# A change to a kernel

A Trainium2 kernel in raw Bass. Each change is traced through the code before it is run; then its result is given, and at the end why.

## The inputs

The reference program's inputs, by name, type and shape:

~~~text
x: float32 [8, 64, 512]
ctx_1024: float32 [8, 1601, 256]
L0_xattn_Wq: float32 [512, 2048]
L0_xattn_Wk: float32 [256, 2048]
L0_xattn_Wv: float32 [256, 2048]
L0_xattn_Wo: float32 [2048, 512]
L0_xattn_gq: float32 [128]
L0_xattn_gk: float32 [128]
L0_attn_w_attn: float32 [512, 1536]
L0_attn_b_attn: float32 [1536]
L0_attn_w_proj: float32 [512, 512]
L0_attn_b_proj: float32 [512]
L0_ffn_w_gate_up: float32 [4096, 512]
L0_ffn_w_proj: float32 [512, 2048]
~~~

## The kernel

This version passes the check below. Parts that the changes do not touch are left out, as marked.

~~~python
from contextlib import ExitStack
import concourse.bass as bass
import numpy as np
from concourse import mybir
F32 = mybir.dt.float32
F32R = mybir.dt.float32r
BF16 = mybir.dt.bfloat16
ALU = mybir.AluOpType
ACT = mybir.ActivationFunctionType
AX_X = mybir.AxisListType.X
P = 128
BANK = 512
# ... lines 13 to 23 left out
def products(pe, dst, l_hi, l_lo, r_hi, r_lo, first, last):
    pe.matmul(dst, l_hi, r_hi, start=first, stop=False)
    pe.matmul(dst, l_hi, r_lo, start=False, stop=False)
    return pe.matmul(dst, l_lo, r_hi, start=False, stop=last)
def low_part(dve, lo, src, hi):
    return dve.tensor_tensor(lo, src, hi.bitcast(F32), ALU.subtract)
def perceiver_block(nc, x, ctx, ctxT, wq, wk, wkT, wv, wo, gq, gk, w_attn, b_qk, b_v, w_proj, b_proj,
                    wguT, wpT, out):
    B, TQ, DM = x.shape
    TK, CD = ctx.shape[1], ctx.shape[2]
    HD = gq.shape[0]
    H = wq.shape[1] // HD
    NT = B * TQ
    MT = NT // P
    KD = DM // P
    KC = CD // P
    HQ = H * TQ
    GH = BANK // HD
    NG = H // GH
# ... lines 43 to 46 left out
    FT = FF // P
    NJ = FF // BANK
    NQK = 2 * DM // P
# ... lines 50 to 53 left out
    with ExitStack() as whole:
        def sem(name):
            return whole.enter_context(nc.semaphore(name))
        ps = whole.enter_context(nc.psum_tensor("ps", [P, 8 * BANK], F32))
        def bank(i, n=1):
            return ps[:, i * BANK:(i + n) * BANK]
        qk_dram = nc.dram_tensor("qk_scratch", [B, P, KC * HQ], F32, kind="Internal").ap()
        pc_dram = nc.dram_tensor("pc_scratch", [B, P, KC * HQ], F32, kind="Internal").ap()
# ... lines 62 to 76 left out
        wk_hi = keys.take("wk_hi", [P, KC, H * HD], F32R)
        wk_lo = keys.take("wk_lo", [P, KC, H * HD], F32R)
# ... lines 79 to 82 left out
        k_sum = keys.take("k_sum", [P, 2, H])
        k_mean = keys.take("k_mean", [P, 2, H])
        k_log = keys.take("k_log", [P, H])
        k_step = keys.take("k_step", [P, H])
        k_rstd = keys.take("k_rstd", [P, 2, H])
# ... lines 88 to 104 left out
        folded = work.take("folded", [P, KC, B, GH, TQ])
# ... lines 106 to 143 left out
        pc_raw0 = over.take("pc_raw0", [P, B, KC, GH * TQ])
        pc_raw1 = over.take("pc_raw1", [P, B, KC, GH * TQ])
# ... lines 146 to 152 left out
        pc_hi = value_work.take("pc_hi", [P, NH3, KC, B, TQ], F32R)
        pc_lo = value_work.take("pc_lo", [P, NH3, KC, B, TQ], F32R)
# ... lines 155 to 159 left out
        wa_hi = attn_weights.take("wa_hi", [P, 2, KD, BANK], F32R)
        wa_lo = attn_weights.take("wa_lo", [P, 2, KD, BANK], F32R)
# ... lines 162 to 166 left out
        qkT = work.take("qkT", [P, NQK, NT])
# ... lines 168 to 173 left out
        bias_qk = work.take("bias_qk", [P, NQK])
        mask = work.take("mask", [P, TQ])
        mask_b = work.take("mask_b", [P, TQ])
        sc = work.take("sc", [P, 2, SH, TQ])
# ... lines 178 to 231 left out
        ln_hi, ln_lo = sem("ln_hi"), sem("ln_lo")
# ... lines 233 to 265 left out
        value_mm, oT_hi_done, oT_lo_done, wo_mm = (
            sem("value_mm"), sem("oT_hi_done"), sem("oT_lo_done"), sem("wo_mm"))
# ... lines 268 to 272 left out
        mask_done = sem("mask_done")
        x1_done = sem("x1_done")
        qk_mm, qk_biased = sem("qk_mm"), sem("qk_biased")
        v_mm, v_biased = sem("v_mm"), sem("v_biased")
        causal_mm, causal_scaled, causal_max, causal_shift, causal_exped = (
            sem("causal_mm"), sem("causal_scaled"), sem("causal_max"), sem("causal_shift"), sem("causal_exped"))
# ... lines 279 to 287 left out
        down_mm, ssq_mm, h_var, h_rstd_done, y_done = (
            sem("down_mm"), sem("ssq_mm"), sem("h_var"), sem("h_rstd_done"), sem("y_done"))
        out_stored = [sem(f"out_stored{m}") for m in range(MT)]
        def max_count(s):
            return tiles[s][0] * (TT - 1) + max(tiles[s][1], 1)
        sum_count = max_count
        def evacuations(b, part=None):
            before = KC * min(b, B - 2) + NG * max(b - (B - 2), 0)
            if part is not None:
                return before + part + 1
            return before + (KC if b < B - 2 else NG)
        def fold_free(pe, j):
            if j >= 3:
                gc, h = divmod(j - 3, GH)
                if h == 0:
                    pe.wait_ge(fold_dve, gc + 1)
                else:
                    pe.wait_ge(fold_act, 3 * gc + h)
        WIDEN_EARLY = ("POOL", "ACT", "POOL", "POOL")
        WIDEN_LATE = ("DVE", "POOL", "ACT", "POOL")
        widen_order = [0, 1]
        for f in range(FT):
            j, fc = f // 4, f % 4
            if fc == 0:
                widen_order.append(3 * j + 2)
            elif fc < 3 and j + 1 < NJ:
                widen_order.append(3 * (j + 1) + fc - 1)
        def widen_done(pe, blk):
            i = widen_order.index(blk)
            late = max(i - 1, 0)
            pe.wait_ge(wide_act, i + 1)
            pe.wait_ge(wide_pool, 3 * min(i + 1, 2) + 2 * late)
            if late:
                pe.wait_ge(wide_dve, late)
        GATE_BANKS, UP_BANKS = (0, 6), (1, 7)
        Q_BANKS, T_BANKS, F_BANKS = (7, 0, 1), (2, 3), (4, 5, 6)
        NQT = NG * MT
        WK_STEPS = (1, 3, 5, 7, 8, 10, 11, 13)
        S_BANK, AV_BANK, LAST_AV_BANK, O_BANK = 2, 4, 0, 4
        SUM_BANKS = (2, 4)
# ... lines 328 to 334 stand in the diff
        def pe_program(pe):
            for m in range(MT):
                if m == 0:
                    pe.wait_ge(consts, 3)
                if m >= 2:
                    pe.wait_ge(ln_lo, m - 1)
                pe.wait_ge(ln_norm, m + 1)
                for k in range(KD):
                    t = pe.transpose(bank(m % 2)[:, k * P:(k + 1) * P], q_n[:, m % 2, k * P:(k + 1) * P], ident[:])
                t.then_inc(ln_turned, 1)
            folds = 0
            def fold(g, c):
                nonlocal folds
                if c == 0:
                    pe.wait_ge(qT_lo_done, MT * (g + 1))
                pe.wait_ge(wkT_lo_done, KC * g + c + 1)
                half = slice(c * P, (c + 1) * P)
                for h in range(GH):
                    fold_free(pe, folds)
                    products(pe, bank(F_BANKS[folds % 3]), wkT_hi[:, h, half], wkT_lo[:, h, half],
                             qT_hi[:, g % 2, h], qT_lo[:, g % 2, h], True, True).then_inc(fold_mm, 1)
                    folds += 1
            free = {0: (q_normed, 14), 1: (q_normed, 15)}
            def key_bank(s, g):
                kb, cols, i = g % 2, slice(g * BANK, (g + 1) * BANK), s % 4
                if g == 0:
                    pe.wait_ge(cT_lo_done, s + 1)
                if s == 0 and g == 0:
                    pe.wait_ge(wk_lo_done, KC * NG)
                pe.wait_ge(*free[kb])
                for k in range(KC):
                    done = products(pe, bank(kb), cT_hi[:, i, k], cT_lo[:, i, k],
                                    wk_hi[:, k, cols], wk_lo[:, k, cols], k == 0, k == KC - 1)
                done.then_inc(keys_mm, 1)
                free[kb] = (k_squared, NG * s + g + 1)
            for n in range(NQT + 3):
                g, m = divmod(n, MT)
                if n < NQT:
                    cols = slice(m * P, (m + 1) * P)
                    if g == 0:
# ... lines 375 to 379 left out
                    for k in range(KD):
                        if m == 0:
                            pe.wait_ge(wq_lo_done, KD * g + k + 1)
                        done = products(pe, bank(Q_BANKS[n % 3]), xT_hi[:, k, cols], xT_lo[:, k, cols],
                                        wq_hi[:, g % 2, k], wq_lo[:, g % 2, k], k == 0, k == KD - 1)
                    done.then_inc(q_mm, 1)
# ... lines 386 to 403 left out
            def scores(s, half):
                b, t, n = tiles[s]
                i, hh = s % 4, slice(half * BANK, (half + 1) * BANK)
                if half == 0:
# ... lines 408 to 413 left out
                for k in range(KC):
                    done = products(pe, bank(S_BANK + half), cT_hi[:, i, k], cT_lo[:, i, k],
                                    fq_hi[:, b % 2, k, hh], fq_lo[:, b % 2, k, hh], k == 0, k == KC - 1)
                if half == 1:
                    done.then_inc(scores_mm, 1)
            def weighted_context(v, c2):
# ... lines 420 to 425 left out
                elif t == 0 and b == B - 1 and c2 == 0:
                    pe.wait_ge(k_squared, NG * N)
                elif t == 0 and b == B - 1:
                    pe.wait_ge(sum_refined, 2 * (B - 2) + 1)
                first = AV_BANK if b < B - 1 else LAST_AV_BANK
                cc = slice(c2 * P, (c2 + 1) * P)
                for half in range(2):
                    hh = slice(half * BANK, (half + 1) * BANK)
                    done = products(pe, bank(first + c2 * 2 + half), cn_hi[0:n, v % 2, cc], cn_lo[0:n, v % 2, cc],
                                    p_hi[0:n, v % 2, hh], p_lo[0:n, v % 2, hh], t == 0, t == TT - 1)
                done.then_inc(av_mm, 1)
            def denominators(b):
# ... lines 438 to 444 left out
                for half in range(2):
                    hh, dst = slice(half * BANK, (half + 1) * BANK), bank(SUM_BANKS[b - (B - 2)] + half)
                    pe.matmul(dst, ones[:], run_sum_hi[:, hh], start=True, stop=False)
                    done = pe.matmul(dst, ones[:], run_sum_lo[:, hh], start=False, stop=True)
                done.then_inc(sum_spread, 1)
            for s in range(N + LAG_AV):
# ... lines 451 to 463 left out
                        denominators(B - 1)
                if s == 0:
                    for c in range(KC):
                        fold(NG - 1, c)
                if s == 1:
                    for half in range(2):
                        scores(0, half)
            for head in range(H + 1):
                if head < H:
                    i = head % NH3
                    pe.wait_ge(wv_lo_done, head + 1)
                    pe.wait_ge(pc_lo_done, KC * (head + 1))
                    if head < 2:
                        pe.wait_ge(evacuated, evacuations(B - 1))
                    else:
                        pe.wait_ge(oT_lo_done, head - 1)
                    for k in range(KC):
                        sums_hi, sums_lo = (pc[:, i, k].rearrange("p b q -> p (b q)") for pc in (pc_hi, pc_lo))
                        done = products(pe, bank(head % 2), wv_hi[:, i, k], wv_lo[:, i, k], sums_hi, sums_lo,
                                        k == 0, k == KC - 1)
                    done.then_inc(value_mm, 1)
                heads = [head - 1] if 1 <= head < H - 1 else [H - 2, H - 1] if head == H else []
                if heads:
                    pe.wait_ge(oT_lo_done, heads[-1] + 1)
                    pe.wait_ge(wo_lo_done, heads[-1] + 1)
                for m in range(MT if heads else 0):
                    cols = slice(m * P, (m + 1) * P)
                    for hd in heads:
                        done = products(pe, bank(O_BANK + m), oT_hi[:, hd % 2, cols], oT_lo[:, hd % 2, cols],
                                        wo_hi[:, hd % NH3], wo_lo[:, hd % NH3], hd == 0, hd == H - 1)
                    if head == H:
                        done.then_inc(o_done, 1)
                    elif m == MT - 1:
                        done.then_inc(wo_mm, 1)
            def y_turn(m):
                pe.wait_ge(ln_norm, MT + m + 1)
                if m >= 2:
                    pe.wait_ge(ln_lo, MT + m - 1)
                for k in range(KD):
# ... lines 503 to 535 stand in the diff
                    done = products(pe, bank(bk), yT_hi[:, k, cols], yT_lo[:, k, cols], wa_hi[:, 0, k], wa_lo[:, 0, k],
# ... lines 537 to 544 stand in the diff
                for j in range(HPB):
                    for r in range(4):
                        rows = slice(r * SD, (r + 1) * SD)
                        for half in range(2):
                            tk = slice(m * P + half * TQ, m * P + (half + 1) * TQ)
                            dst = ps[half * TQ:(half + 1) * TQ, r * BANK + j * TQ:r * BANK + (j + 1) * TQ]
                            done = pe.matmul(dst, qkT[rows, j, tk], qkT[rows, NQK // 2 + j, tk], start=True, stop=True)
                done.then_inc(causal_mm, 1)
            def attend(m):
                for step in range(5):
                    if step < 4:
                        g, tb = step, 4 + step % 2
                        if step == 0:
                            pe.wait_ge(diag_top, m + 1)
                            pe.wait_ge(diag_low, m + 1)
                        if m == 0 and step < 2:
                            pe.wait_ge(qk_biased, 2 * NQK)
                        else:
                            pe.wait_ge(pT_copied, 4 * m + step - 1)
                        for h in range(4):
                            t = pe.transpose(bank(tb)[:, h * P:(h + 1) * P], p_diag[:, m % 2, 4 * g + h, :], ident[:])
                        t.then_inc(pT_turned, 1)
                    if step >= 1:
                        g = step - 1
                        pe.wait_ge(pT_copied, 4 * m + g + 1)
                        if g == 0:
                            pe.wait_ge(v_biased, MT)
                            if m > 0:
                                pe.wait_ge(aT_lo_done, m)
                        for h in range(4):
                            head = 4 * g + h
                            done = pe.matmul(
                                ps[h * SD:(h + 1) * SD, 6 * BANK + g * P:6 * BANK + (g + 1) * P],
                                v_nat[:, m, head * SD:(head + 1) * SD], pT[:, g, h * P:(h + 1) * P],
                                start=True, stop=True)
                        done.then_inc(attend_mm, 1)
            def output(m):
                cols = slice(m * P, (m + 1) * P)
                pe.wait_ge(aT_lo_done, m + 1)
                if m == 0:
                    pe.wait_ge(wa_lo_done, 4 * KD)
                    pe.wait_ge(v_biased, MT)
                else:
                    pe.wait_ge(x2_done, m)
                for k in range(KD):
                    done = products(pe, bank(7), aT_hi[:, k, cols], aT_lo[:, k, cols], wa_hi[:, 1, k], wa_lo[:, 1, k],
                                    k == 0, k == KD - 1)
                done.then_inc(proj_mm, 1)
            def z_turn(m):
                pe.wait_ge(ln_norm, 2 * MT + m + 1)
                if m == 0:
                    pe.wait_ge(causal_scaled, 4 * MT)
                if m >= 2:
                    pe.wait_ge(ln_lo, 2 * MT + m - 1)
                for k in range(KD):
                    t = pe.transpose(bank(2 + m % 2)[:, k * P:(k + 1) * P], normed[:, m % 2, k * P:(k + 1) * P],
                                     ident[:])
                t.then_inc(ln_turned, 1)
            y_turn(0)
            y_turn(1)
            for j in range(NQK // 2):
                qk_chunk(0, j)
            y_turn(2)
# ... lines 608 to 624 stand in the diff
                if m >= 2:
                    z_turn(m - 2)
            output(MT - 1)
            def gate_or_up(f, up, m0, m1):
                bk, blk = (UP_BANKS if up else GATE_BANKS)[f % 2], 3 * (f // 4) + up
                ws, toks = slice(f % 4 * P, (f % 4 + 1) * P), slice(m0 * P, m1 * P)
                if f % 4 == 0:
                    widen_done(pe, blk)
                if f == 0 and m0 == 0:
                    if up:
                        pe.wait_ge(causal_scaled, 4 * MT)
                    pe.wait_ge(ln_lo, 2 * MT + 2)
                if f == 0 and m0 == 2:
                    pe.wait_ge(ln_lo, 2 * MT + MT)
                if f == 1:
                    if up:
                        pe.wait_ge(x2_done, MT)
                    else:
                        pe.wait_ge(aT_lo_done, MT)
                if f >= 2:
                    if up:
                        pe.wait_ge(h_done, f - 1)
                    else:
                        pe.wait_ge(silu_done, f - 1)
                for k in range(KD):
                    pe.matmul(bank(bk)[:, toks], wt[:, blk, k, ws], zT_hi[:, k, toks], start=k == 0, stop=False)
                    done = pe.matmul(bank(bk)[:, toks], wt[:, blk, k, ws], zT_lo[:, k, toks],
                                     start=False, stop=k == KD - 1)
                if m1 == MT:
                    done.then_inc(up_mm if up else gate_mm, 1)
            def down(f):
                pe.wait_ge(h_lo_done, f + 1)
                if f % 4 == 0:
                    widen_done(pe, 3 * (f // 4) + 2)
                for m in range(MT):
                    cols = slice(m * P, (m + 1) * P)
                    dst, w = bank(2 + m), wt[:, 3 * (f // 4) + 2, f % 4]
                    if f == 0:
                        if m < 2:
                            pe.wait_ge(ln_lo, 2 * MT + MT)
                        else:
                            pe.wait_ge(pT_copied, 4 * MT)
                    pe.matmul(dst, hT_hi[:, f % 2, cols], w, start=f == 0, stop=False)
                    done = pe.matmul(dst, hT_lo[:, f % 2, cols], w, start=False, stop=f == FT - 1)
                    if m == MT - 1 or f == FT - 1:
                        done.then_inc(down_mm, 1)
# ... lines 671 to 681 left out
            for m in range(MT):
                done = pe.matmul(bank(7)[:, m:m + 1], sq_sum[:, m * P:(m + 1) * P], ones_col[:], start=True, stop=True)
            done.then_inc(ssq_mm, 1)
            down(FT - 1)
        def dve_program(dve):
            def stats(m, first, r):
                i = r * MT + m
                dve.wait_ge(*first)
# ... lines 690 to 694 left out
            def norm(m, dst, r):
                dve.wait_ge(ln_rstd, r * MT + m + 1)
                dve.tensor_scalar(dst, resid[:, m, :], stat[:, m, 6:7], stat[:, m, 7:8],
                                  ALU.subtract, ALU.mult).then_inc(ln_norm, 1)
            def low_turned(m, bk, hi, lo, r):
                cols = slice(m * P, (m + 1) * P)
                dve.wait_ge(ln_hi, r * MT + m + 1)
                low_part(dve, lo[:, :, cols], bank(bk).rearrange("p (k t) -> p k t", k=KD),
# ... lines 703 to 706 left out
            def low_wkT(g, c):
                half = slice(c * P, (c + 1) * P)
                dve.wait_ge(wkT_hi_done, KC * g + c + 1)
                low_part(dve, wkT_lo[:, :, half], wkT_raw[:, g % 2, :, half],
                         wkT_hi[:, :, half]).then_inc(wkT_lo_done, 1)
# ... lines 712 to 743 left out
            for n in range(NQT + 3):
# ... lines 745 to 778 left out
                if n in WK_STEPS:
                    low_wk(WK_STEPS.index(n))
# ... lines 781 to 813 left out
            def scale_scores(s):
# ... lines 815 to 820 left out
                dve.tensor_tensor(
                    ring_slot(s).rearrange("p (h q) -> p h q", h=H),
                    bank(S_BANK, 2)[0:n].rearrange("p (h q) -> p h q", h=H),
                    k_rstd[0:n, s % 2].unsqueeze(2).broadcast_to([n, H, TQ]), ALU.mult).then_inc(scaled, 1)
# ... lines 825 to 873 left out
            def evacuate(b):
# ... lines 875 to 879 left out
                else:
                    dve.wait_ge(av_mm, KC * TT * (b + 1))
                    for g in range(NG):
                        cols = slice(g * width, (g + 1) * width)
                        to = slice((g - 2) * width, (g - 1) * width) if b == B - 1 else cols
                        dst = pc_raw[g][:, b] if g < 2 else pc_out[:, :, to]
                        dve.tensor_tensor(
                            dst, bank(AV_BANK if b < B - 1 else LAST_AV_BANK, 4).rearrange("p (c n) -> p c n", c=KC)[:, :, cols],
                            recip[:, cols].unsqueeze(1).broadcast_to([P, KC, width]), ALU.mult).then_inc(evacuated, 1)
            def ternary_round(i):
                first = 5 * i
                dve.wait_ge(w_groups, i + 1)
                dve.tensor_scalar(w_scale[:], bank(S_BANK), 1.0 / GROUP, 1e-8, ALU.mult, ALU.max).then_inc(w_steps, 1)
                dve.wait_ge(w_steps, first + 1)
# ... lines 894 to 897 left out
                dve.wait_ge(w_steps, first + 2)
                dve.tensor_tensor(w_q[:], w_q[:], w_scale[:], ALU.mult).then_inc(w_steps, 1)
                dve.wait_ge(w_steps, first + 3)
                dve.tensor_tensor(w_q[:], w_q[:], w_abs[:], ALU.subtract).then_inc(w_steps, 1)
                dve.wait_ge(w_steps, first + 4)
                dve.tensor_tensor(w_q[:], w_q[:], w_abs[:], ALU.add).then_inc(w_steps, 1)
                dve.wait_ge(w_steps, first + 5)
# ... lines 905 to 914 left out
            for s in range(N + LAG_AV):
# ... lines 916 to 947 left out
                if s < N and tiles[s][0] + 1 < B and tiles[s][1] in FQ_STEPS:
                    low_fq(tiles[s][0] + 1, FQ_STEPS.index(tiles[s][1]))
                if s in piece_at:
                    ternary_round(piece_at[s])
                if s + 2 < N and tiles[s][1] == 0:
                    low_cT(s + 2)
                if ends:
                    sum_refine(tiles[v][0])
                if s < N:
                    key_mean(s)
                if num:
                    low_cn(u)
                if s == N + 3:
                    for head in range(NH3):
                        low_head_weights(head)
            def low_pc(head):
                g, h, i = head // GH, head % GH, head % NH3
                qs = slice(h * TQ, (h + 1) * TQ)
                for k in range(KC):
                    dve.wait_ge(pc_hi_done, KC * head + k + 1)
                    low_part(dve, pc_lo[:, i, k], pc_raw[g % 2][:, :, k, qs], pc_hi[:, i, k]).then_inc(pc_lo_done, 1)
            def low_wa(n, k):
                i = [(0, 0), (1, 0), (0, 1), (1, 1), (0, 2), (1, 2), (0, 3), (1, 3)].index((n, k)) \
                    if n < 2 else n * KD + k
                dve.wait_ge(wa_hi_done, i + 1)
                low_part(dve, wa_lo[:, n % 2, k], wa_raw[n][:, k], wa_hi[:, n % 2, k]).then_inc(wa_lo_done, 1)
            evacuate(B - 1)
            low_pc(0)
            low_pc(1)
            for head in range(H):
                dve.wait_ge(oT_hi_done, head + 1)
                low_part(dve, oT_lo[:, head % 2], bank(head % 2), oT_hi[:, head % 2]).then_inc(oT_lo_done, 1)
                if head + 2 < H:
                    if head + 2 >= NH3:
                        low_head_weights(head + 2)
                    low_pc(head + 2)
                if head >= 3 * GH:
                    for n in range(2):
                        low_wa(n, head - 3 * GH)
            def add_value_output(m):
                dve.wait_ge(o_done, m + 1)
                dve.tensor_tensor(resid[:, m, :], resid[:, m, :], bank(O_BANK + m), ALU.add).then_inc(x1_done, 1)
                stats(m, (x1_done, m + 1), 1)
            def y_normalise(m):
# ... lines 992 to 1006 stand in the diff
                    dve.wait_ge(bias_in[1], 16)
                dve.tensor_tensor(v_nat[:, m], bank(6 + m % 2), bias_v[:], ALU.add).then_inc(v_biased, 1)
            def causal_shifted(m):
                i = m % 2
                dve.wait_ge(causal_mm, m + 1)
                if m == 0:
                    dve.wait_ge(mask_done, 1)
                if m >= 2:
                    dve.wait_ge(diag_top, m - 1)
                    dve.wait_ge(diag_low, m - 1)
                for r in range(4):
                    dve.scalar_tensor_tensor(
                        out=sc[:, i].rearrange("p (j r) k -> p r j k", r=4)[:, r],
                        in0=bank(r)[:, 0:HPB * TQ].rearrange("p (j k) -> p j k", j=HPB),
                        scalar=float(SD) ** -0.5,
                        in1=mask[:].unsqueeze(1).broadcast_to([P, HPB, TQ]),
                        op0=ALU.mult, op1=ALU.add).then_inc(causal_scaled, 1)
                dve.wait_ge(causal_scaled, 4 * (m + 1))
                dve.tensor_reduce(row_max[:, i], sc[:, i], AX_X, ALU.max).then_inc(causal_max, 1)
                dve.wait_ge(causal_max, m + 1)
                dve.tensor_tensor(sc[:, i], sc[:, i], row_max[:, i].unsqueeze(2).broadcast_to([P, SH, TQ]),
                                  ALU.subtract).then_inc(causal_shift, 1)
            def causal_probs(m):
                i, hp = m % 2, slice(0, TQ)
                dve.wait_ge(causal_exped, m + 1)
                dve.tensor_reduce(row_scale[:, i], sc[:, i], AX_X, ALU.add).then_inc(causal_sum, 1)
                dve.wait_ge(causal_sum, m + 1)
                dve.reciprocal(row_scale[:, i], row_scale[:, i]).then_inc(causal_rec, 1)
                dve.wait_ge(causal_rec, m + 1)
                if m == 0:
                    dve.wait_ge(consts, 12)
                if m >= 2:
                    dve.wait_ge(pT_turned, 4 * (m - 1))
                dve.tensor_tensor(p_diag[hp, i, :, hp], sc[hp, i], row_scale[hp, i].unsqueeze(2).broadcast_to(
                    [TQ, SH, TQ]), ALU.mult).then_inc(diag_top, 1)
            def output(m):
                dve.wait_ge(proj_mm, m + 1)
                dve.wait_ge(biased, m + 1)
                dve.tensor_tensor(resid[:, m, :], resid[:, m, :], bank(7), ALU.add).then_inc(x2_done, 1)
                stats(m, (x2_done, m + 1), 2)
            def z_normalise(m):
                if m >= 2:
                    dve.wait_ge(ln_turned, 2 * MT + m - 1)
                norm(m, normed[:, m % 2, :], 2)
            dve.wait_ge(consts, 14)
            dve.tensor_copy(mask[TQ:P], mask_b[TQ:P]).then_inc(mask_done, 1)
            add_value_output(0)
            add_value_output(1)
            y_normalise(0)
            y_normalise(1)
            add_value_output(2)
            low_turned(0, 2, yT_hi, yT_lo, 1)
            low_turned(1, 3, yT_hi, yT_lo, 1)
            add_value_output(3)
            y_normalise(2)
            y_normalise(3)
            for j in range(NQK // 2):
                qk_bias(0, j)
            low_turned(2, 2, yT_hi, yT_lo, 1)
# ... lines 1066 to 1089 stand in the diff
                         aT_hi[:, :, cols]).then_inc(aT_lo_done, 1)
                if m >= 2:
                    z_normalise(m - 2)
                if m >= 1:
                    output(m - 1)
                if m >= 3:
                    low_turned(m - 3, 2 + (m - 3) % 2, zT_hi, zT_lo, 2)
            z_normalise(MT - 2)
            low_turned(MT - 3, 2 + (MT - 3) % 2, zT_hi, zT_lo, 2)
            output(MT - 1)
            z_normalise(MT - 1)
            low_turned(MT - 2, 2 + (MT - 2) % 2, zT_hi, zT_lo, 2)
            low_turned(MT - 1, 2 + (MT - 1) % 2, zT_hi, zT_lo, 2)
            dve.wait_ge(proj_mm, MT)
            dve.wait_ge(attend_mm, 4 * MT)
            for f in range(FT):
                i = f % 2
                dve.wait_ge(silu_done, f + 1)
                dve.wait_ge(up_mm, f + 1)
                if f >= 2:
                    dve.wait_ge(h_squared, f - 1)
                dve.tensor_tensor(hT[:, i], silu[:, i], bank(UP_BANKS[i]), ALU.mult).then_inc(h_done, 1)
                dve.wait_ge(h_hi_done, f + 1)
                dve.wait_ge(h_done, f + 1)
                low_part(dve, hT_lo[:, i], hT[:, i], hT_hi[:, i]).then_inc(h_lo_done, 1)
                fc = f % 4
                blk = 3 * (f // 4) + 2 if fc == 0 else 3 * (f // 4 + 1) + fc - 1 if fc < 3 and f // 4 + 1 < NJ else None
                if blk is not None:
                    dve.tensor_copy(wt[:, blk, 0], w_bf[:, blk, 0]).then_inc(wide_dve, 1)
            dve.wait_ge(ssq_mm, 1)
            dve.tensor_scalar(h_rstd[:], bank(7)[:, 0:MT], 1.0 / FF, FFN_EPS, ALU.mult, ALU.add).then_inc(h_var, 1)
            dve.wait_ge(h_rstd_done, 1)
            for m in range(MT):
                dve.wait_ge(down_mm, FT - 1 + m + 1)
                dve.scalar_tensor_tensor(out=y_out[:, m], in0=bank(2 + m), scalar=h_rstd[:, m:m + 1],
                                         in1=resid[:, m, :], op0=ALU.mult, op1=ALU.add).then_inc(y_done, 1)
        def act_program(act):
            act.preload_act_table_set("natural_log_exp_and_others")
            def high_turned(m, bk, hi, r):
                act.wait_ge(ln_turned, r * MT + m + 1)
                act.copy(hi[:, :, m * P:(m + 1) * P], bank(bk).rearrange("p (k t) -> p k t", k=KD)).then_inc(ln_hi, 1)
# ... lines 1131 to 1136 left out
            def high_wkT(g, c):
                half = slice(c * P, (c + 1) * P)
# ... lines 1139 to 1142 left out
                act.copy(wkT_hi[:, :, half], wkT_raw[:, g % 2, :, half]).then_inc(wkT_hi_done, 1)
# ... lines 1144 to 1152 left out
            def fold_copies(g, c):
# ... lines 1154 to 1163 left out
                first = c * HQ + g * GH * TQ
                act.dma_start(qk_dram[1:B, :, first:first + GH * TQ].rearrange("b p n -> p b n"),
# ... lines 1166 to 1172 left out
            for n in range(NQT + 3):
# ... lines 1174 to 1198 left out
                if n in WK_STEPS:
                    high_wk(WK_STEPS.index(n))
# ... lines 1201 to 1220 left out
            def key_square(s, g):
# ... lines 1222 to 1230 left out
                for h in range(GH):
                    head = bank(g % 2)[0:n, h * HD:(h + 1) * HD]
                    done = act.activation(head, head, ACT.Square, accum_out=k_sum[0:n, i, g * GH + h:g * GH + h + 1])
                done.then_inc(k_squared, 1)
# ... lines 1235 to 1281 left out
            for s in range(N + LAG_AV):
# ... lines 1283 to 1306 left out
                if key and tiles[s][0] + 1 < B and tiles[s][1] in FQ_STEPS:
                    high_fq(tiles[s][0] + 1, FQ_STEPS.index(tiles[s][1]))
# ... lines 1309 to 1326 left out
            def high_pc(head):
                g, h, i = head // GH, head % GH, head % NH3
                qs = slice(h * TQ, (h + 1) * TQ)
                if h == 0:
                    for c2 in range(KC):
                        act.wait_ge(pc_in[2 * (g % 2) + c2], 16 * (g // 2 + 1))
                if head in (0, GH):
                    act.wait_ge(evacuated, evacuations(B - 1, g))
                if head >= NH3:
                    act.wait_ge(value_mm, head - NH3 + 1)
                for k in range(KC):
                    act.copy(pc_hi[:, i, k], pc_raw[g % 2][:, :, k, qs]).then_inc(pc_hi_done, 1)
            def high_wa(n, k):
                if k == 0:
                    act.wait_ge(wa_in[n], 16)
                act.copy(wa_hi[:, n % 2, k], wa_raw[n][:, k]).then_inc(wa_hi_done, 1)
            sum_log(B - 1)
            sum_guess(B - 1)
            act.wait_ge(p_lo_done, N)
            high_pc(0)
            high_pc(1)
            for head in range(H):
                act.wait_ge(value_mm, head + 1)
                if head >= 2:
                    act.wait_ge(wo_mm, head - 1)
                act.copy(oT_hi[:, head % 2], bank(head % 2)).then_inc(oT_hi_done, 1)
                if head + 2 < H:
                    if head + 2 >= NH3:
                        high_head_weights(head + 2)
                    high_pc(head + 2)
                if head >= 3 * GH:
                    for n in range(2):
                        high_wa(n, head - 3 * GH)
            def causal_exp(m):
                act.wait_ge(causal_shift, m + 1)
                act.activation(sc[:, m % 2], sc[:, m % 2], ACT.Exp).then_inc(causal_exped, 1)
            def widen(blk, k):
                if blk == 0:
                    act.wait_ge(w_bf_in, 16)
                act.copy(wt[:, blk, k], w_bf[:, blk, k]).then_inc(wide_act, 1)
            for m in range(2):
# ... lines 1368 to 1389 stand in the diff
                act.copy(aT_hi[:, :, m * P:(m + 1) * P], bank(6).rearrange("p (k t) -> p k t", k=KD)).then_inc(
                    aT_hi_done, 1)
                if m >= 2:
                    if m == 2:
                        act.wait_ge(causal_mm, MT)
                    widen(m - 2, 1)
                if m >= 3:
                    act.wait_ge(v_mm, MT)
                    high_turned(m - 3, 2 + (m - 3) % 2, zT_hi, 2)
            high_turned(MT - 3, 2 + (MT - 3) % 2, zT_hi, 2)
            high_turned(MT - 2, 2 + (MT - 2) % 2, zT_hi, 2)
            high_turned(MT - 1, 2 + (MT - 1) % 2, zT_hi, 2)
            act.wait_ge(proj_mm, MT)
            act.wait_ge(attend_mm, 4 * MT)
            for f in range(FT):
                i, fc = f % 2, f % 4
                act.wait_ge(gate_mm, f + 1)
                if f >= 2:
                    act.wait_ge(h_done, f - 1)
                act.activation(silu[:, i], bank(GATE_BANKS[i]), ACT.Silu).then_inc(silu_done, 1)
                act.wait_ge(h_done, f + 1)
                if f >= 2:
                    act.wait_ge(down_mm, f - 1)
                act.copy(hT_hi[:, i], hT[:, i]).then_inc(h_hi_done, 1)
                if f >= 2:
                    act.wait_ge(h_sq_added, f - 1)
                act.activation(h_sq[:, i], hT[:, i], ACT.Square).then_inc(h_squared, 1)
                blk = 3 * (f // 4) + 2 if fc == 0 else 3 * (f // 4 + 1) + fc - 1 if fc < 3 and f // 4 + 1 < NJ else None
                if blk is not None:
                    widen(blk, 2)
        def pool_program(pool):
            pool.memset(ident[:], 0.0).then_inc(consts, 1)
            pool.memset(neg_half[:], -0.5).then_inc(consts, 1)
            pool.wait_ge(consts, 1)
            pool.affine_select(out=ident[:], in_=ident[:], compare_op=ALU.not_equal, fill=1.0, base=0,
                               pattern=[[-1, P]], channel_multiplier=1).then_inc(consts, 1)
            pool.memset(group_ones[:], 0.0).then_inc(consts, 1)
            pool.wait_ge(consts, 4)
            for g in range(P // GROUP):
                gs = slice(g * GROUP, (g + 1) * GROUP)
# ... lines 1430 to 1435 left out
            def keep_first(g, c):
                pool.wait_ge(fold_dve, KC * g + c + 1)
                pool.wait_ge(fold_act, 3 * (KC * g + c + 1))
                first = (fq_raw, run_max)[c]
                pool.tensor_scalar(
                    first[:, g * width:(g + 1) * width], folded[:, c, 0].rearrange("p h q -> p (h q)"), 1.0, 0.0,
# ... lines 1442 to 1484 left out
            pool.affine_select(out=mask[:], in_=mask[:], compare_op=ALU.is_ge, fill=NEG, base=0,
                               pattern=[[-1, TQ]], channel_multiplier=1).then_inc(consts, 1)
            pool.affine_select(out=mask_b[:], in_=mask_b[:], compare_op=ALU.is_ge, fill=NEG, base=-TQ,
                               pattern=[[-1, TQ]], channel_multiplier=1).then_inc(consts, 1)
            for m in range(MT):
                inverse_root(m, 1)
            def diagonal_low(m):
                i, hp = m % 2, slice(TQ, P)
# ... lines 1493 to 1498 left out
                pool.tensor_tensor(p_diag[hp, i, :, hp], sc[hp, i], row_scale[hp, i].unsqueeze(2).broadcast_to(
                    [TQ, SH, TQ]), ALU.mult).then_inc(diag_low, 1)
# ... lines 1501 to 1537 left out
        def sp_program(sp):
# ... lines 1539 to 1596 left out
            def load_pc(g, b0, b1):
                for c2 in range(KC):
                    first = c2 * HQ + g * width
                    sp.dma_start(pc_raw[g % 2][:, b0:b1, c2, :],
                                 pc_dram[b0:b1, :, first:first + width].rearrange("b p n -> p b n")).then_inc(
                                     pc_in[2 * (g % 2) + c2], 16)
            def store_context(b):
                sp.wait_ge(evacuated, evacuations(b))
                dst = pc_dram[b].rearrange("p (k n) -> p k n", k=KC)
                if b < B - 2:
                    sp.dma_start(dst, pc_out[:]).then_inc(pc_stored, 16)
                elif b == B - 2:
                    sp.dma_start(dst[:, :, 2 * width:], pc_out[:, :, 2 * width:]).then_inc(pc_stored, 16)
                else:
                    sp.dma_start(dst[:, :, 2 * width:], pc_out[:, :, 0:2 * width]).then_inc(pc_stored, 16)
# ... lines 1612 to 1655 left out
            for head in range(H):
# ... lines 1657 to 1668 left out
            sp.wait_ge(pc_lo_done, KC * H)
# ... lines 1670 to 1716 left out
~~~

## The check

Each version is built for the chip and then run in the instruction-level simulator with its race detector on. The run must end, and the outputs must be finite and agree with the reference within bounds. A version can fail by a data race, a semaphore race, a deadlock, NaN or inf, wrong values, a read of memory that it has not written, or a refusal by the build. The simulator fills memory that was never written with NaN and refuses most reads of bytes that still belong to an earlier tile.

## Change 1, to the kernel above

~~~diff
--- before.py
+++ after.py
@@ -328,7 +328,8 @@
         WHOLE = 2
         def spread_sum(b):
             return col_sum[:] if b < B - 2 else bank(SUM_BANKS[b - (B - 2)], 2)
-        QK_BANKS = (0, 1, 4, 5)
+        QK_BANKS = ((0, 1, 4, 5), (4, 5, 6, 7))
+        QK_CHUNKS = [(m0, j) for m0 in (0, 2) for j in range(NQK)]
         PW = BANK // P
         HPB = SH // 4
         width = GH * TQ
@@ -503,33 +504,31 @@
                     t = pe.transpose(bank(2 + m % 2)[:, k * P:(k + 1) * P], normed[:, m % 2, k * P:(k + 1) * P],
                                      ident[:])
                 t.then_inc(ln_turned, 1)
-            qk_count = 0
             def qk_chunk(m0, j):
-                nonlocal qk_count
-                n, jj = j // PW, j % PW
+                n, jj, i = j // PW, j % PW, QK_CHUNKS.index((m0, j))
                 ws, toks = slice(jj * P, (jj + 1) * P), slice(m0 * P, (m0 + 2) * P)
-                bk = QK_BANKS[qk_count % 4]
                 if j == 0:
                     pe.wait_ge(ln_lo, MT + m0 + 2)
                     pe.wait_ge(wa_lo_done, 2 * KD)
-                if qk_count < 2:
-                    pe.wait_ge(oT_lo_done, H - 1 + qk_count)
-                elif qk_count < 4:
-                    pe.wait_ge(x1_done, qk_count - 1)
+                if i < 2:
+                    pe.wait_ge(oT_lo_done, H - 1 + i)
+                elif i < 4:
+                    pe.wait_ge(x1_done, i - 1)
+                elif m0 == 2 and j in (2, 3):
+                    pe.wait_ge(x1_done, j + 1)
                 else:
-                    pe.wait_ge(qk_biased, qk_count - 3)
+                    pe.wait_ge(qk_biased, i - 3)
                 for k in range(KD):
-                    done = products(pe, bank(bk)[:, 0:2 * P], wa_hi[:, n, k, ws], wa_lo[:, n, k, ws],
+                    done = products(pe, bank(QK_BANKS[m0 // 2][j % 4])[:, 0:2 * P], wa_hi[:, n, k, ws], wa_lo[:, n, k, ws],
                                     yT_hi[:, k, toks], yT_lo[:, k, toks], k == 0, k == KD - 1)
                 done.then_inc(qk_mm, 1)
-                qk_count += 1
             def values(m):
                 bk = 6 + m % 2
                 cols = slice(m * P, (m + 1) * P)
                 if m == 0:
                     pe.wait_ge(wa_lo_done, 3 * KD)
                 if m < 2:
-                    pe.wait_ge(x1_done, m + 3)
+                    pe.wait_ge(qk_biased, 2 * NQK)
                 else:
                     pe.wait_ge(v_biased, m - 1)
                 for k in range(KD):
@@ -537,8 +536,8 @@
                                     k == 0, k == KD - 1)
                 done.then_inc(v_mm, 1)
             def causal_scores(m):
+                pe.wait_ge(qk_biased, NQK if m < 2 else 2 * NQK)
                 if m == 0:
-                    pe.wait_ge(qk_biased, 2 * NQK)
                     pe.wait_ge(ln_lo, MT + MT)
                 else:
                     pe.wait_ge(causal_scaled, 4 * m)
@@ -608,17 +607,19 @@
             y_turn(3)
             for j in range(NQK // 2, NQK):
                 qk_chunk(0, j)
-            for j in range(NQK):
+            causal_scores(0)
+            for j in range(NQK // 2):
+                qk_chunk(2, j)
+            causal_scores(1)
+            for j in range(NQK // 2, NQK):
                 qk_chunk(2, j)
             values(0)
+            causal_scores(2)
             values(1)
-            causal_scores(0)
             values(2)
+            causal_scores(3)
             values(3)
-            causal_scores(1)
             for m in range(MT):
-                if m + 2 < MT:
-                    causal_scores(m + 2)
                 attend(m)
                 if m >= 1:
                     output(m - 1)
@@ -992,15 +993,13 @@
                 if m >= 2:
                     dve.wait_ge(ln_turned, MT + m - 1)
                 norm(m, normed[:, m % 2, :], 1)
-            qk_count = 0
             def qk_bias(m0, j):
-                nonlocal qk_count
-                dve.wait_ge(qk_mm, qk_count + 1)
-                if qk_count == 0:
+                i = QK_CHUNKS.index((m0, j))
+                dve.wait_ge(qk_mm, i + 1)
+                if i == 0:
                     dve.wait_ge(bias_in[0], 16)
-                dve.tensor_scalar(qkT[:, j, m0 * P:(m0 + 2) * P], bank(QK_BANKS[qk_count % 4])[:, 0:2 * P],
+                dve.tensor_scalar(qkT[:, j, m0 * P:(m0 + 2) * P], bank(QK_BANKS[m0 // 2][j % 4])[:, 0:2 * P],
                                   bias_qk[:, j:j + 1], None, ALU.add).then_inc(qk_biased, 1)
-                qk_count += 1
             def value_bias(m):
                 dve.wait_ge(v_mm, m + 1)
                 if m == 0:
@@ -1066,24 +1065,29 @@
             low_turned(3, 3, yT_hi, yT_lo, 1)
             for j in range(NQK // 2, NQK):
                 qk_bias(0, j)
-            for j in range(NQK):
+            for j in range(NQK // 2):
                 qk_bias(2, j)
-                if j >= NQK // 2:
-                    low_wa(2, j - NQK // 2)
+                if j == 0:
+                    causal_shifted(0)
+            for j in range(NQK // 2, NQK):
+                qk_bias(2, j)
+                low_wa(2, j - NQK // 2)
+                if j == NQK // 2:
+                    causal_probs(0)
+                if j == NQK - 1:
+                    causal_shifted(1)
             value_bias(0)
+            causal_probs(1)
             value_bias(1)
-            causal_shifted(0)
+            causal_shifted(2)
             value_bias(2)
-            causal_probs(0)
-            value_bias(3)
-            causal_shifted(1)
             for k in range(KD):
                 low_wa(3, k)
+            value_bias(3)
+            causal_shifted(3)
             for m in range(MT):
-                if m + 1 < MT:
-                    causal_probs(m + 1)
                 if m + 2 < MT:
-                    causal_shifted(m + 2)
+                    causal_probs(m + 2)
                 dve.wait_ge(aT_hi_done, m + 1)
                 cols = slice(m * P, (m + 1) * P)
                 low_part(dve, aT_lo[:, :, cols], bank(6).rearrange("p (k t) -> p k t", k=KD),
@@ -1368,22 +1372,23 @@
                 high_turned(m, 2 + m % 2, yT_hi, 1)
             for m in range(2, MT):
                 high_turned(m, 2 + m % 2, yT_hi, 1)
+            causal_exp(0)
             act.wait_ge(qk_mm, 2 * NQK - NQK // 2)
             for k in range(KD):
                 high_wa(2, k)
-            causal_exp(0)
             causal_exp(1)
             act.wait_ge(qk_mm, 2 * NQK)
             for k in range(KD):
                 high_wa(3, k)
+            causal_exp(2)
             for m in range(MT):
                 for g in range(4):
                     act.wait_ge(pT_turned, 4 * m + g + 1)
                     if m > 0:
                         act.wait_ge(attend_mm, 4 * (m - 1) + g + 1)
                     act.copy(pT[:, g], bank(4 + g % 2)).then_inc(pT_copied, 1)
-                if m + 2 < MT:
-                    causal_exp(m + 2)
+                if m == 0:
+                    causal_exp(3)
                 if m + 2 == MT - 1:
                     act.activation(gk_col[:], gain[:], ACT.Silu)
                 act.wait_ge(attend_mm, 4 * (m + 1))
~~~

### Trace

1. The diff, hunk by hunk.
- `QK_BANKS` becomes two rows, and `QK_CHUNKS` lists 16 pairs.
- `qk_chunk` takes its count from the index and its bank from the row. It gains an `x1_done` branch.
- `values` waits `qk_biased` instead of `x1_done` for m < 2.
- `causal_scores` waits `qk_biased` 8 or 16.
- The PE order interleaves causal scores with the second half of the chunks and with the values.
- `qk_bias` takes the same index and bank.
- The DVE order moves `causal_shifted`, `causal_probs` and `low_wa(3)` earlier.
- The ACT order moves `causal_exp` earlier.

2. Sizes. Transposes fill one bank with KD*P, and `down` uses banks 2+m beside gate banks 0, 6, 1, 7. That gives KD=4, MT=4 and NQK=8. `p_diag[..., 4*g+h]` with g,h<4 gives SH=16, and HPB=4. The index i equals j for m0=0 and 8+j for m0=2. DVE still calls `qk_bias` in order 0..15 and PE issues chunks in that order, so `qk_mm` and `qk_biased` counts keep their meaning.

3. Chunk banks, first half. i=0,1 use banks 0,1 after `oT_lo_done` H-1 and H. i=2,3 use banks 4,5 after `x1_done` 1 and 2, which drain O_BANK+0 and +1. i=4..7 wait `qk_biased` 1..4, and their banks' previous users are i=0..3. These match.

4. Second half. i=8 uses bank 4, last used by i=6 (6%4=2, bank 4), which needs `qk_biased` 7. Its own wait is i-3=5. Is bank 4 overwritten while DVE reads it? `causal_scores(0)` stands earlier on the PE queue and begins with `pe.wait_ge(qk_biased, NQK ...)`, that is 8. The PE has therefore already passed 8, which also covers i=9 on bank 5 (user i=7). i=10 uses bank 6 after `x1_done` 3, and i=11 uses bank 7 after 4. i=12..15 wait 9..12, for users 8..11 on the same banks. All sixteen are ordered.

5. `values(0)` uses bank 6 and `values(1)` bank 7. Their last users are i=14 and i=15, and the wait for 16 covers both. The removed `x1_done` 3 and 4 were passed on the PE queue at i=10 and 11. `values(2)` and `values(3)` wait `v_biased` 1 and 2.

6. `causal_scores` reads `qkT[rows, j, tk]` and the `NQK // 2 + j` planes. For m=0,1 tk lies in tokens 0..255, which chunks 0..7 wrote (`m0 * P:(m0 + 2) * P`), so 8 is enough. For m=2,3 the wait is 16. Banks 0..3 are written: 0 and 1 were last drained by bias 4..7, covered by 8. Banks 2 and 3 held the y transposes, and `ln_lo` 8 covers DVE, whose low parts follow ACT's `ln_hi`. m≥1 waits `causal_scaled` 4m, four increments per block. Row group r writes bank r only, so the PSUM page's warning in the Trainium skill about different row tiles in one bank is kept.

7. Collisions. While DVE reads banks 0..3 in `causal_shifted(0)`, PE writes banks 4..7 for chunks 8..11, and the next score block waits for the scaling. `causal_shifted(1)` runs beside values on 6 and 7. No bank is shared.

8. Weights. `high_wa(2,k)` overwrites `wa_hi[:, 0]`, read by chunks j<4, last i=11. ACT waits `qk_mm` 12. `low_wa(2,k)` follows `wa_hi_done`, so `wa_lo` slot 0 is covered too. `high_wa(3,k)` waits `qk_mm` 16, which covers slot 1. `values` waits `wa_lo_done` 12 and `output` waits 16; DVE emits the low parts in that order.

9. Is there a cycle? DVE does bias 8, then `causal_shifted(0)`, needing `causal_mm` 1, which PE issues before chunk 8. Then it does bias 9..11. PE `causal_scores(1)` needs `causal_scaled` 4, already emitted. ACT `causal_exp(0)` needs `causal_shift` 1, then `qk_mm` 12. DVE at j=4 does bias 12, `low_wa(2,0)` (ACT needs `qk_mm` 12), then `causal_probs(0)` on exp 1. At j=7 `causal_shifted(1)` needs `causal_mm` 2. The first half closes.

10. Next, PE `values(0)`; `causal_scores(2)` on `causal_scaled` 8; `values(1)`; `values(2)` on `v_biased` 1; `causal_scores(3)` on 12; `values(3)`. DVE does value bias 0, probs 1 (exp 2, needing shift 2), value bias 1, shifted 2 (`causal_mm` 3, diag 1), which releases 12. It then does value bias 2, low weights 3 (ACT after exp 1 and `qk_mm` 16), value bias 3 and shifted 3 (`causal_mm` 4, diag 2). ACT exp 2 needs shift 3, which is before nothing that ACT withholds.

11. Attend loop. PE `attend(0)` needs diag 1, `qk_biased` 16 and `v_biased` 4. ACT copies pT 1..4 and then does `causal_exp(3)` on shift 4, emitted before DVE's loop. DVE at m=0 does probs 2: exp 3 and `pT_turned` 4. At m=1 probs 3 needs exp 4 and `pT_turned` 8. `attend(1)` needs diag 2 and `aT_lo_done` 1, which DVE gave at m=0. The later trips add no `causal_probs` on DVE.

12. Reuse of `sc`, `row_scale` and `p_diag`. `causal_shifted(2)` overwrites `sc[:, 0]` after diag_top 1 and diag_low 1; shifted 3 waits for 2. `row_scale` for 2 and 3 is written only after those waits. `p_diag` for m≥2 still waits `pT_turned` 4(m-1). `row_max` slot reuse follows probs 0 and 1, whose exp waits imply the subtract finished.

13. `causal_mm` 4 used to follow all of `values` on the PE queue and now precedes `values(3)`. Who relied on it? ACT's `widen(m-2,1)` at m=2 waits it, but ACT has already waited `attend_mm` 12, and `attend` follows `values(3)` on PE, where matmuls complete in program order. zT has its own `v_mm` MT wait. The Pool widening and SP loads are in left-out lines and cannot be settled. Later, `z_turn(0)` waits `causal_scaled` 16 for banks 2 and 3, and attend's bank 6 and output's bank 7 wait `v_biased` 4.

14. Weighing: no printed line shows a fault. The riskiest new access is chunk i=8 writing bank 4 with an own wait of only 5; the wait for 8 at the head of `causal_scores(0)` closes it. The residue is the hidden Pool and SP waits on moved counts. The forecast is a pass.

Verdict before the run: it passes the check (chance of passing: 86 in 100).

### Result

The version passed the check. It also gave the right result on a Trainium2 chip.

## Why change 1 passed

A near version failed with a data race:

~~~text
PsumBankConflict: PSUM bank conflict (core 0): PE WRITE(ps) and the earlier DVE READ(ps) both use PSUM bank 0, partitions 0-31, and nothing orders them: the earlier instruction is DVE instruction #1823 and engine PE is only synchronized with DVE instructions through #1821.
[cut]
~~~

From that version to this one:

~~~diff
--- before.py
+++ after.py
@@ -538,8 +538,8 @@
             def causal_scores(m):
                 pe.wait_ge(qk_biased, NQK if m < 2 else 2 * NQK)
-                if m < 2:
+                if m == 0:
                     pe.wait_ge(ln_lo, MT + MT)
                 else:
-                    pe.wait_ge(causal_scaled, 4 * (m - 1))
+                    pe.wait_ge(causal_scaled, 4 * m)
                 for j in range(HPB):
                     for r in range(4):
@@ -547,6 +547,5 @@
                         for half in range(2):
                             tk = slice(m * P + half * TQ, m * P + (half + 1) * TQ)
-                            first = r * BANK + (m % 2) * HPB * TQ + j * TQ
-                            dst = ps[half * TQ:(half + 1) * TQ, first:first + TQ]
+                            dst = ps[half * TQ:(half + 1) * TQ, r * BANK + j * TQ:r * BANK + (j + 1) * TQ]
                             done = pe.matmul(dst, qkT[rows, j, tk], qkT[rows, NQK // 2 + j, tk], start=True, stop=True)
                 done.then_inc(causal_mm, 1)
@@ -1018,5 +1017,5 @@
                     dve.scalar_tensor_tensor(
                         out=sc[:, i].rearrange("p (j r) k -> p r j k", r=4)[:, r],
-                        in0=bank(r)[:, i * HPB * TQ:(i + 1) * HPB * TQ].rearrange("p (j k) -> p j k", j=HPB),
+                        in0=bank(r)[:, 0:HPB * TQ].rearrange("p (j k) -> p j k", j=HPB),
                         scalar=float(SD) ** -0.5,
                         in1=mask[:].unsqueeze(1).broadcast_to([P, HPB, TQ]),
@@ -1081,9 +1080,9 @@
             causal_probs(1)
             value_bias(1)
+            causal_shifted(2)
             value_bias(2)
             for k in range(KD):
                 low_wa(3, k)
             value_bias(3)
-            causal_shifted(2)
             causal_shifted(3)
             for m in range(MT):
~~~

The easiest place to break is `causal_scores(1)`. It now follows chunks 8 to 11 on PE and writes banks 0 to 3, which `causal_shifted(0)` reads on DVE through `in0=bank(r)`. Both touch all four partition quadrants. `pe.wait_ge(causal_scaled, 4 * m)` keeps it right: for m=1 it asks for 4, one increment per bank read. For m=2 and 3 it asks for 8 and 12.

The near version gave m=0 and m=1 only the `ln_lo` wait after `qk_biased` 8, and asked for 4*(m-1) from m=2. It put odd blocks in the other half of each bank's columns, so no byte clashed. The message still reports PE WRITE against DVE READ on bank 0, partitions 0-31. The pair is likely `causal_scores(1)` against the r=0 read of `causal_shifted(0)`. DVE issues the bias of chunk 7, the bias of chunk 8, then that read. This fits "only synchronized ... through #1821" and #1823, if the eighth `qk_biased` increment belongs to #1821.

The printed message names a bank and a partition range, no columns. The deciding rule, on the Trainium skill's PSUM page, is that two engines must be ordered per bank and 32-partition quadrant, disjoint columns included. The near version was not run on a chip as far as is shown. The passing one gave the right result there.

The trace in hindsight. The forecast was right. Steps 6 and 7 decided it: "m≥1 waits `causal_scaled` 4m" and "the next score block waits for the scaling" are what the near version lacked. Step 14 instead ranked chunk i=8 on bank 4 as riskiest; its closure at 8 is sound, since bank 4's last bias is the seventh.

Step 6 is false in one detail: "0 and 1 were last drained by bias 4..7". Chunks 4 and 5 use banks 0 and 1; chunks 6 and 7 use banks 4 and 5. The wait for 8 covers all four.

Step 13 left the Pool and SP counts open because their lines are not printed. The pass settles them for the simulator's check, and the chip result shows right output in the run reported.

To carry over. When score blocks are moved so that one may be written while another engine reads the previous one, check that each block waits for all the reads of the same PSUM bank and quadrant; separate columns do not replace that wait.
